# A change to a kernel

A Trainium2 kernel in raw Bass. Each change is traced through the code before it is run; then its result is given, and at the end why.

## The inputs

The reference program's inputs, by name, type and shape:

~~~text
x: float32 [2, 256, 128]
ctx_1024: float32 [2, 512, 128]
L0_attn_w_qkv: float32 [16, 3, 128, 64]
L0_attn_w_o: float32 [1024, 128]
L0_xattn_sim_alpha: float32 [1]
L0_xattn_sim_beta: float32 [1]
L0_ffn_W1: float32 [8, 128, 512]
L0_ffn_b1: float32 [8, 512]
L0_ffn_W2: float32 [8, 512, 128]
L0_ffn_b2: float32 [8, 128]
L0_ffn_Wr: float32 [128, 8]
L0_ffn_br: float32 [8]
~~~

## The kernel

This version passes the check below.

~~~python
from contextlib import ExitStack
import concourse.bass as bass
from concourse import mybir
F32 = mybir.dt.float32
F32R = mybir.dt.float32r
U32 = mybir.dt.uint32
ALU = mybir.AluOpType
ACT = mybir.ActivationFunctionType
AX_X = mybir.AxisListType.X
P = 128
EPS = 1e-5
def decoder_layer(nc, x, ctx, w_qkv, w_o, sim_alpha, sim_beta, W1, b1, W2, b2, Wr, br, out):
    B, S, D = x.shape
    H, _, _, N = w_qkv.shape
    K = ctx.shape[1]
    E, _, HID = W1.shape
    T = B * S
    TT = T // P
    QT = S // P
    KT = K // P
    PAIRS = H // 2
    STEPS = B * PAIRS
    UNITS = 2 * STEPS
    HC = HID // P
    CH = E * HC
    CP = CH // 2
    AHEAD = 2
    NQK, NP, NPT, NH, NW = 3, 3, 4, 6, 4
    SCALE = float(N) ** -0.5
    WALL = 3 * H * N
    assert D == P and N == 64 and S == 256 and B == 2 and K == 512 and HID == 512 and HC % 2 == 0
    with ExitStack() as stack:
        def sb(name, shape, dt=F32):
            return stack.enter_context(nc.sbuf_tensor(name, shape, dt))
        def sem(name):
            return stack.enter_context(nc.semaphore(name))
        ident = sb("ident", [P, P])
        ones = sb("ones", [P, 2])
        iota_k = sb("iota_k", [P, K])
        xr = sb("xr", [P, TT, D])
        ctx_sb = sb("ctx_sb", [P, B * KT, D])
        ctxT = sb("ctxT", [P, B, K])
        wqkv = sb("wqkv", [P, 3, H * N])
        whi = sb("whi", [P, WALL], F32R)
        wlo = sb("wlo", [P, WALL], F32R)
        wo = sb("wo", [P, PAIRS, D])
        ab = sb("ab", [P, 2])
        nab = sb("nab", [P, 4])
        wraw = sb("wraw", [P, NW, HID])
        w1hi = sb("w1hi", [P, E, HID], F32R)
        w1lo = sb("w1lo", [P, E, HID], F32R)
        w2hi = sb("w2hi", [P, E, HC, D], F32R)
        w2lo = sb("w2lo", [P, E, HC, D], F32R)
        b1s = sb("b1s", [P, CH])
        b1r = sb("b1r", [CH, P])
        b2s = sb("b2s", [E, D])
        wr = sb("wr", [P, E])
        brb = sb("brb", [P, E])
        stats = sb("stats", [P, 3, TT, 6])
        mv = sb("mv", [P, 3, TT, 2])
        vare = sb("vare", [P, 3, TT])
        half = sb("half", [P, TT])
        rstd = sb("rstd", [P, 3, TT])
        xn = sb("xn", [P, TT, D])
        xThi = sb("xThi", [P, T], F32R)
        xTlo = sb("xTlo", [P, T], F32R)
        v = sb("v", [P, TT, H * N])
        qk = sb("qk", [P, NQK, 2, 2 * S], F32R)
        kB = sb("kB", [P, NQK, 2, S], F32R)
        nmax = sb("nmax", [P, UNITS, QT])
        den = sb("den", [P, UNITS, QT])
        rden = sb("rden", [P, UNITS, QT])
        probs = sb("probs", [P, NP, QT, S])
        probsT = sb("probsT", [P, NPT, QT, S])
        oT = sb("oT", [P, 2, S])
        xnT = sb("xnT", [P, T])
        expn = sb("expn", [P, QT, K])
        top8 = sb("top8", [P, TT, 8])
        idx8 = sb("idx8", [P, TT, 8], U32)
        idxf = sb("idxf", [P, TT])
        mask = sb("mask", [P, QT, K], F32R)
        ones_r = sb("ones_r", [P, 2], F32R)
        smax = sb("smax", [P, TT])
        xm = sb("xm", [P, QT, D])
        xmhi = sb("xmhi", [P, QT, D], F32R)
        xmlo = sb("xmlo", [P, QT, D], F32R)
        th = sb("th", [P, QT, K])
        cnt1 = sb("cnt1", [P, B, KT])
        rcnt = sb("rcnt", [P, B, KT])
        outk = sb("outk", [P, KT, D])
        lg = sb("lg", [P, TT, E])
        lg8 = sb("lg8", [P, TT, 8])
        lsh = sb("lsh", [P, TT, E])
        lex = sb("lex", [P, TT, E])
        keep = sb("keep", [P, TT, E])
        wun = sb("wun", [P, TT, E])
        wsum = sb("wsum", [P, TT])
        wrec = sb("wrec", [P, TT])
        wgt = sb("wgt", [P, TT, E])
        wgtT = sb("wgtT", [E, T])
        wide = v[:, 0:2].rearrange("p t (e s) -> p (t e) s", s=S)
        wrow = v[0:1, 2:4].rearrange("p t (e s) -> p (t e) s", s=S)
        accT = probs[:, 0].rearrange("p t s -> p (t s)")
        term = oT
        def hidden_full(n):
            return wqkv[:, :, :].rearrange("p a n -> p (a n)")[:, n % NH * 2 * S:(n % NH + 1) * 2 * S]\
                .rearrange("p (c s) -> p c s", c=2)
        def hidden_half(which, n):
            at = n % NH * 2 * S
            return which[:, at:at + 2 * S].rearrange("p (c s) -> p c s", c=2)
        bank = [stack.enter_context(nc.psum_tensor(f"bank{n}", [P, 512], F32)) for n in range(8)]
        bank_scores, bank_turned = bank[0:2], bank[2:4]
        bank_proj, bank_o, bank_out, bank_m = bank[4:8]
        bank_expert = [bank_o, bank_proj]
        def proj_bank(s):
            return bank_turned[1] if s == 1 else bank_proj
        def ring(n):
            return bank[n % 4][:, :]
        ld_x, ld_w, ld_ctx, ld_wo, ld_ab, ld_small, ld_b1 = (
            sem(n) for n in ("ld_x", "ld_w", "ld_ctx", "ld_wo", "ld_ab", "ld_small", "ld_b1"))
        ld_x = [sem(f"ld_x{b}") for b in range(B)]
        ld_w = [sem(f"ld_w{n}") for n in range(6)]
        ld_e = [sem(f"ld_e{n}") for n in range(2 * E)]
        stored = sem("stored")
        identity_ready = sem("identity_ready")
        zeroed = sem("zeroed")
        iota_ready = sem("iota_ready")
        const_ready = sem("const_ready")
        whi_ready = sem("whi_ready")
        wlo_ready = sem("wlo_ready")
        ehi_ready = sem("ehi_ready")
        elo_ready = sem("elo_ready")
        stat_done = sem("stat_done")
        var_ready = sem("var_ready")
        rstd_ready = sem("rstd_ready")
        norm_ready = sem("norm_ready")
        xT_psum = sem("xT_psum")
        xThi_ready = sem("xThi_ready")
        xTlo_ready = sem("xTlo_ready")
        ctxT_psum = sem("ctxT_psum")
        ctxT_ready = sem("ctxT_ready")
        b1T_psum = sem("b1T_psum")
        b1_ready = sem("b1_ready")
        x2nT_ready = sem("x2nT_ready")
        x3nT_ready = sem("x3nT_ready")
        x3_split = sem("x3_split")
        v_psum = sem("v_psum")
        v_ready = sem("v_ready")
        proj_psum = sem("proj_psum")
        proj_hi = sem("proj_hi")
        proj_lo = sem("proj_lo")
        swapped = [sem(f"swapped{n}") for n in range(NQK)]
        scores_ready = sem("scores_ready")
        max_ready = sem("max_ready")
        exp_ready = sem("exp_ready")
        rden_ready = sem("rden_ready")
        probs_ready = sem("probs_ready")
        pT_psum = sem("pT_psum")
        pT_ready = sem("pT_ready")
        av_done = sem("av_done")
        oT_ready = sem("oT_ready")
        out_done = sem("out_done")
        x1_ready = sem("x1_ready")
        sim_psum = sem("sim_psum")
        expn_ready = sem("expn_ready")
        tanh_ready = sem("tanh_ready")
        sim_ready = sem("sim_ready")
        sT_psum = sem("sT_psum")
        sT_ready = sem("sT_ready")
        xm_ready = sem("xm_ready")
        cnt_psum = sem("cnt_psum")
        cnt_read = sem("cnt_read")
        agg_psum = sem("agg_psum")
        outk_ready = sem("outk_ready")
        xout_psum = sem("xout_psum")
        x2_ready = sem("x2_ready")
        logit_psum = sem("logit_psum")
        shift_ready = sem("shift_ready")
        lexp_ready = sem("lexp_ready")
        wgt_ready = sem("wgt_ready")
        wgtT_psum = sem("wgtT_psum")
        wgtT_ready = sem("wgtT_ready")
        h_psum = sem("h_psum")
        h_ready = sem("h_ready")
        h_hi_even = sem("h_hi_even")
        h_hi_odd = sem("h_hi_odd")
        h_lo = sem("h_lo")
        eo_psum = sem("eo_psum")
        eo_read = sem("eo_read")
        bias_psum = sem("bias_psum")
        acc_ready = sem("acc_ready")
        gathered = sem("gathered")
        wide_ready = sem("wide_ready")
        sum_ready = sem("sum_ready")
        back_psum = sem("back_psum")
        final = sem("final")
        x_t = x.rearrange("b (t p) d -> p (b t) d", p=P)
        out_t = out.rearrange("b (t p) d -> p (b t) d", p=P)
        HALF = H * N // 2
        WPIECES = [(0, 0), (1, 0), (2, 0), (2, 1), (0, 1), (1, 1)]
        VPIECES = [(0, 0), (1, 0), (0, 1), (1, 1), (2, 0), (3, 0), (2, 1), (3, 1)]
        def wcols(a, first, count):
            return slice(a * H * N + first, a * H * N + first + count)
        NORMS = [(0, 0), (0, 1), (1, 0), (2, 0), (1, 1), (2, 1)]
        block = stack.enter_context(nc.Block())
        @block.sync
        def _(sp):
            def piece(n):
                a, h2 = WPIECES[n]
                sp.dma_start(wqkv[:, a, h2 * HALF:(h2 + 1) * HALF].rearrange("p (h n) -> p h n", n=N),
                             w_qkv[h2 * H // 2:(h2 + 1) * H // 2, a].rearrange("h d n -> d h n")).then_inc(ld_w[n], 16)
            def expert(n):
                if n >= NW:
                    sp.wait_ge(elo_ready, n - NW + 1)
                src = W1[n] if n < E else W2[n - E].rearrange("(c p) d -> p c d", p=P)
                dst = wraw[:, n % NW] if n < E else wraw[:, n % NW].rearrange("p (c d) -> p c d", d=D)
                sp.dma_start(dst, src).then_inc(ld_e[n], 16)
            sp.dma_start(xr[:, 0:QT], x_t[:, 0:QT]).then_inc(ld_x[0], 16)
            for n in range(6):
                piece(n)
            sp.dma_start(wo[:, :, :], w_o.rearrange("(c p) d -> p c d", p=P)).then_inc(ld_wo, 16)
            for n in range(NW):
                expert(n)
            sp.dma_start(ctx_sb[:, :, :], ctx.rearrange("b (c p) d -> p (b c) d", p=P)).then_inc(ld_ctx, 16)
            sp.dma_start(ab[:, 0:1], sim_alpha.partition_broadcast(P)).then_inc(ld_ab, 16)
            sp.dma_start(ab[:, 1:2], sim_beta.partition_broadcast(P)).then_inc(ld_ab, 16)
            sp.dma_start(b1r[:, :], b1.rearrange("e (c p) -> (e c) p", p=P)).then_inc(ld_b1, 16)
            sp.dma_start(b2s[:, :], b2).then_inc(ld_small, 16)
            sp.dma_start(wr[:, :], Wr).then_inc(ld_small, 16)
            sp.dma_start(brb[:, :], br.partition_broadcast(P)).then_inc(ld_small, 16)
            for s in range(STEPS):
                sp.wait_ge(proj_lo, s + 1)
                sp.dma_start(kB[0:N, s % NQK].bitcast(F32), qk[N:P, s % NQK, :, S:2 * S].bitcast(F32)).then_inc(swapped[s % NQK], 16)
                sp.dma_start(kB[N:P, s % NQK].bitcast(F32), qk[0:N, s % NQK, :, S:2 * S].bitcast(F32)).then_inc(swapped[s % NQK], 16)
                if NW + s < 2 * E:
                    expert(NW + s)
            for b in range(B):
                sp.wait_ge(wgtT_ready, b + 1)
                sp.wait_ge(av_done, STEPS)
                if b:
                    sp.wait_ge(wide_ready, b)
                sp.dma_start(wrow, wgtT[:, b * S:(b + 1) * S]).then_inc(gathered, 16)
            for b in range(B):
                sp.wait_ge(final, b + 1)
                sp.dma_start(out_t[:, b * QT:(b + 1) * QT], xr[:, b * QT:(b + 1) * QT]).then_inc(stored, 16)
            sp.wait_ge(stored, 16 * B)
        @block.gpsimd
        def _(pool):
            def split(n):
                pool.wait_ge(ld_e[n], 16)
                hi = w1hi[:, n] if n < E else w2hi[:, n - E].rearrange("p c d -> p (c d)")
                lo = w1lo[:, n] if n < E else w2lo[:, n - E].rearrange("p c d -> p (c d)")
                nc.gpsimd.tensor_copy(hi, wraw[:, n % NW]).then_inc(ehi_ready, 1)
                pool.wait_ge(ehi_ready, n + 1)
                nc.gpsimd.tensor_tensor(lo, wraw[:, n % NW], hi.bitcast(F32), ALU.subtract).then_inc(elo_ready, 1)
            def root(m):
                n, b = NORMS[m]
                pool.wait_ge(var_ready, m + 1)
                nc.gpsimd.tensor_tensor(rstd[:, n, b * QT:(b + 1) * QT], vare[:, n, b * QT:(b + 1) * QT],
                                        half[:, 0:QT], ALU.pow).then_inc(rstd_ready, 1)
            def widen(b):
                pool.wait_ge(gathered, 16 * (b + 1))
                if b:
                    pool.wait_ge(eo_read, b * E)
                nc.gpsimd.partition_broadcast(wide[:, :, :].rearrange("p e s -> p (e s)"),
                                              wrow.rearrange("p e s -> p (e s)")).then_inc(wide_ready, 1)
            nc.gpsimd.memset(ident[:, :], 0.0).then_inc(zeroed, 1)
            nc.gpsimd.memset(half[:, :], -0.5).then_inc(const_ready, 1)
            nc.gpsimd.memset(ones[:, :], 1.0).then_inc(const_ready, 1)
            pool.wait_ge(zeroed, 1)
            nc.gpsimd.affine_select(out=ident[:, :], in_=ident[:, :], compare_op=ALU.not_equal, fill=1.0,
                                    base=0, pattern=[[-1, P]], channel_multiplier=1).then_inc(identity_ready, 1)
            pool.wait_ge(const_ready, 2)
            root(0)
            root(1)
            nc.gpsimd.iota(iota_k[:, :], [[1, K]], base=0, channel_multiplier=0,
                           allow_small_or_imprecise_dtypes=True).then_inc(iota_ready, 1)
            for n in range(2 * E):
                split(n)
            root(2)
            root(3)
            widen(0)
            root(4)
            root(5)
            widen(1)
        @block.scalar
        def _(act):
            act.dma_start(xr[:, QT:TT], x_t[:, QT:TT]).then_inc(ld_x[1], 16)
            def weights_hi(n):
                act.wait_ge(ld_w[n], 16)
                a, h2 = WPIECES[n]
                nc.scalar.activation(whi[:, wcols(a, h2 * HALF, HALF)], wqkv[:, a, h2 * HALF:(h2 + 1) * HALF],
                                     ACT.Copy, scale=SCALE if a == 0 else 1.0).then_inc(whi_ready, 1)
            def xT_hi(b):
                act.wait_ge(xT_psum, b + 1)
                nc.scalar.activation(xThi[:, b * S:(b + 1) * S], bank_m[:, 0:S], ACT.Copy).then_inc(xThi_ready, 1)
            def copy_v(n):
                act.wait_ge(v_psum, n + 1)
                t, h2 = VPIECES[n]
                nc.scalar.activation(v[:, t, h2 * HALF:(h2 + 1) * HALF], bank_m[:, 0:HALF], ACT.Copy).then_inc(v_ready, 1)
            def high(s):
                act.wait_ge(proj_psum, s + 1)
                if s >= NQK:
                    act.wait_ge(scores_ready, 2 * (s - NQK) + 2)
                for hh in range(2):
                    r = slice(hh * N, (hh + 1) * N)
                    last = nc.scalar.activation(qk[r, s % NQK, hh], proj_bank(s)[r, :], ACT.Copy)
                last.then_inc(proj_hi, 1)
            def exponentials(u):
                act.wait_ge(max_ready, u + 1)
                if u >= NP:
                    act.wait_ge(pT_psum, u - NP + 1)
                for t in range(QT):
                    last = nc.scalar.activation(probs[:, u % NP, t], bank_scores[u % 2][:, t * S:(t + 1) * S], ACT.Exp,
                                                bias=nmax[:, u, t:t + 1], accum_out=den[:, u, t:t + 1])
                last.then_inc(exp_ready, 1)
            def copy_turned(u):
                act.wait_ge(pT_psum, u + 1)
                if u >= NPT:
                    act.wait_ge(av_done, (u - NPT) // 2 + 1)
                nc.scalar.activation(probsT[:, u % NPT].rearrange("p c s -> p (c s)"), bank_turned[u % 2][:, :],
                                     ACT.Copy).then_inc(pT_ready, 1)
            def copy_x2nT(b):
                act.wait_ge(xT_psum, (3, 5)[b])
                nc.scalar.activation(xnT[:, b * S:(b + 1) * S], bank_m[:, 0:S], ACT.Copy).then_inc(x2nT_ready, 1)
            def similarity(t):
                act.wait_ge(const_ready, 3)
                act.wait_ge(sim_psum, t + 1)
                if t >= QT:
                    act.wait_ge(xout_psum, 1)
                nc.scalar.activation(expn[:, t % QT], bank_m[:, :], ACT.Exp, scale=nab[:, 0:1],
                                     bias=nab[:, 1:2]).then_inc(expn_ready, 1)
                nc.scalar.activation(th[:, t % QT], bank_m[:, :], ACT.Tanh, scale=nab[:, 2:3],
                                     bias=nab[:, 3:4]).then_inc(tanh_ready, 1)
            def copy_sT(t):
                act.wait_ge(sT_psum, t + 1)
                act.wait_ge(xm_ready, t + 1)
                nc.scalar.activation(expn[:, t % QT], bank_m[:, :], ACT.Copy).then_inc(sT_ready, 1)
            def copy_x3nT(b):
                act.wait_ge(xT_psum, (4, 6)[b])
                nc.scalar.activation(xnT[:, b * S:(b + 1) * S], bank_m[:, 0:S], ACT.Copy).then_inc(x3nT_ready, 1)
            def router_exp(b):
                act.wait_ge(shift_ready, b + 1)
                nc.scalar.activation(lex[:, b * QT:(b + 1) * QT], lsh[:, b * QT:(b + 1) * QT], ACT.Exp).then_inc(lexp_ready, 1)
            def gelu(n):
                b, c = n // CP, n % CP
                if n == 0:
                    act.wait_ge(b1_ready, 1)
                act.wait_ge(h_psum, n + 1)
                if n >= NH:
                    act.wait_ge(h_lo, n - NH + 1)
                for i in range(2):
                    last = nc.scalar.activation(hidden_full(n)[:, i], ring(n)[:, i * S:(i + 1) * S], ACT.Gelu,
                                                bias=b1s[:, 2 * c + i:2 * c + i + 1])
                last.then_inc(h_ready, 1)
            def gelu_hi(n):
                act.wait_ge(h_ready, n + 1)
                if n >= NH:
                    act.wait_ge(eo_psum, (n - NH) // 2 + 1)
                nc.scalar.activation(hidden_half(whi, n), hidden_full(n), ACT.Copy).then_inc(h_hi_odd, 1)
            xT_hi(0)
            weights_hi(0)
            weights_hi(1)
            high(0)
            xT_hi(1)
            weights_hi(2)
            high(1)
            for i in range(UNITS + 8):
                if i % 2 == 0 and i >= 2 and i // 2 - 1 + AHEAD < STEPS:
                    high(i // 2 - 1 + AHEAD)
                if i < UNITS:
                    exponentials(i)
                if i < 3:
                    weights_hi(3 + i)
                if 0 <= i - 2 < UNITS:
                    copy_turned(i - 2)
                if i < 8:
                    copy_v(i)
                if i == 23:
                    copy_x2nT(0)
                if i == 24:
                    similarity(0)
                if i == 25:
                    similarity(1)
                if i == 26:
                    copy_sT(0)
                if i == 27:
                    copy_sT(1)
                if i == 32:
                    copy_x3nT(0)
                if i == 34:
                    router_exp(0)
            for n in range(2 * CP + 6):
                if n < 2 * CP:
                    gelu(n)
                    if n % 2 == 1:
                        gelu_hi(n)
                if n == 1:
                    copy_x2nT(1)
                if n == 2:
                    similarity(2)
                if n == 3:
                    similarity(3)
                if n == 4:
                    copy_sT(2)
                if n == 5:
                    copy_sT(3)
                if n == 10:
                    copy_x3nT(1)
                if n == 12:
                    router_exp(1)
        @block.tensor
        def _(pe):
            def turn_tiles(m, src):
                b = NORMS[m][1]
                if m == 1:
                    pe.wait_ge(xTlo_ready, 1)
                for g in range(QT):
                    pe.wait_ge(norm_ready, m * QT + g + 1)
                    last = nc.tensor.transpose(bank_m[:, g * P:(g + 1) * P], src[:, b * QT + g], ident[:, :])
                last.then_inc(xT_psum, 1)
            def three(dst, lhs, rhs, first=True, last=True):
                nc.tensor.matmul(dst, lhs[0], rhs[0], start=first, stop=False)
                nc.tensor.matmul(dst, lhs[0], rhs[1], start=False, stop=False)
                return nc.tensor.matmul(dst, lhs[1], rhs[0], start=False, stop=last)
            def project_v(n):
                t, h2 = VPIECES[n]
                if n == 0:
                    pe.wait_ge(xTlo_ready, 2)
                    pe.wait_ge(wlo_ready, 3)
                if n == 2:
                    pe.wait_ge(wlo_ready, 4)
                if n >= 1:
                    pe.wait_ge(v_ready, n)
                cols = wcols(2, h2 * HALF, HALF)
                tok = slice(t * P, (t + 1) * P)
                three(bank_m[:, 0:HALF], (xThi[:, tok], xTlo[:, tok]), (whi[:, cols], wlo[:, cols])).then_inc(v_psum, 1)
            def project(s):
                b, j = s // PAIRS, s % PAIRS
                if s == 0:
                    pe.wait_ge(xTlo_ready, 1)
                if s == PAIRS:
                    pe.wait_ge(xTlo_ready, 2)
                pe.wait_ge(wlo_ready, 2 if j < PAIRS // 2 else 6)
                if s >= 2:
                    pe.wait_ge(proj_lo, s)
                tok = slice(b * S, (b + 1) * S)
                for a in range(2):
                    cols = wcols(a, j * P, P)
                    last = three(proj_bank(s)[:, a * S:(a + 1) * S], (whi[:, cols], wlo[:, cols]),
                                 (xThi[:, tok], xTlo[:, tok]))
                last.then_inc(proj_psum, 1)
            def scores(u):
                s, hh = u // 2, u % 2
                if hh == 0:
                    pe.wait_ge(proj_lo, s + 1)
                    pe.wait_ge(swapped[s % NQK], 32 * (s // NQK + 1))
                if u >= 2:
                    pe.wait_ge(exp_ready, u - 1)
                for t in range(QT):
                    lhs = qk[:, s % NQK, hh, t * P:(t + 1) * P]
                    dst = bank_scores[u % 2][:, t * S:(t + 1) * S]
                    nc.tensor.matmul(dst, lhs, qk[:, s % NQK, hh, S:2 * S], start=True, stop=False)
                    last = nc.tensor.matmul(dst, lhs, kB[:, s % NQK, hh], start=False, stop=True)
                last.then_inc(scores_ready, 1)
            def turn(u):
                pe.wait_ge(probs_ready, u + 1)
                if u >= 2:
                    pe.wait_ge(pT_ready, u - 1)
                for c in range(QT):
                    for t in range(QT):
                        last = nc.tensor.transpose(bank_turned[u % 2][:, c * S + t * P:c * S + (t + 1) * P],
                                                   probs[:, u % NP, t, c * P:(c + 1) * P], ident[:, :])
                last.then_inc(pT_psum, 1)
            def attend(s):
                b, j = s // PAIRS, s % PAIRS
                pe.wait_ge(pT_ready, 2 * s + 2)
                pe.wait_ge(v_ready, 4 * b + (2 if j < PAIRS // 2 else 4))
                if s >= 1:
                    pe.wait_ge(oT_ready, s)
                for c in range(QT):
                    for hh in range(2):
                        h = 2 * j + hh
                        last = nc.tensor.matmul(bank_o[hh * N:(hh + 1) * N, 0:S], v[:, b * QT + c, h * N:(h + 1) * N],
                                                probsT[:, (2 * s + hh) % NPT, c], start=(c == 0), stop=(c == QT - 1))
                last.then_inc(av_done, 1)
            def project_out(s):
                b, j = s // PAIRS, s % PAIRS
                if s == 0:
                    pe.wait_ge(ld_wo, 16)
                if s == PAIRS:
                    pe.wait_ge(x1_ready, 1)
                pe.wait_ge(oT_ready, s + 1)
                for g in range(QT):
                    last = nc.tensor.matmul(bank_out[:, g * P:(g + 1) * P], oT[:, s % 2, g * P:(g + 1) * P], wo[:, j],
                                            start=(j == 0 and g == 0), stop=(j == PAIRS - 1), skip_group_check=True)
                last.then_inc(out_done, 1)
            def turn_context(b):
                if b == 0:
                    pe.wait_ge(ld_ctx, 16)
                    pe.wait_ge(v_ready, 8)
                else:
                    pe.wait_ge(ctxT_ready, 1)
                for c in range(KT):
                    last = nc.tensor.transpose(bank_m[:, c * P:(c + 1) * P], ctx_sb[:, b * KT + c], ident[:, :])
                last.then_inc(ctxT_psum, 1)
            def turn_b1():
                pe.wait_ge(ld_b1, 16)
                pe.wait_ge(ctxT_ready, 2)
                nc.tensor.transpose(bank_m[:, 0:CH], b1r[:, :], ident[0:CH, 0:CH]).then_inc(b1T_psum, 1)
            def similarity(t):
                pe.wait_ge(x2nT_ready, t // QT + 1)
                if t % QT:
                    pe.wait_ge(tanh_ready, t)
                nc.tensor.matmul(bank_m[:, :], xnT[:, t * P:(t + 1) * P], ctxT[:, t // QT], start=True, stop=True)\
                    .then_inc(sim_psum, 1)
            def turn_similarity(t):
                pe.wait_ge(sim_ready, t + 1)
                pe.wait_ge(tanh_ready, (t // QT + 1) * QT)
                if t % QT:
                    pe.wait_ge(sT_ready, t)
                for c in range(KT):
                    last = nc.tensor.transpose(bank_m[:, c * P:(c + 1) * P], th[:, t % QT, c * P:(c + 1) * P], ident[:, :])
                last.then_inc(sT_psum, 1)
            def count(b):
                pe.wait_ge(xm_ready, QT * (b + 1))
                pe.wait_ge(sT_ready, QT * (b + 1))
                for c in range(KT):
                    for g in range(QT):
                        last = nc.tensor.matmul(bank_m[:, 2 * c:2 * c + 2], mask[:, g, c * P:(c + 1) * P], ones_r[:, :],
                                                start=(g == 0), stop=(g == QT - 1))
                last.then_inc(cnt_psum, 1)
            def aggregate(b):
                pe.wait_ge(cnt_read, b + 1)
                for c in range(KT):
                    for g in range(QT):
                        m = mask[:, g, c * P:(c + 1) * P]
                        nc.tensor.matmul(bank_m[:, c * D:(c + 1) * D], m, xmhi[:, g], start=(g == 0), stop=False)
                        last = nc.tensor.matmul(bank_m[:, c * D:(c + 1) * D], m, xmlo[:, g], start=False, stop=(g == QT - 1))
                last.then_inc(agg_psum, 1)
            def cross_out(b):
                pe.wait_ge(outk_ready, b + 1)
                for g in range(QT):
                    for c in range(KT):
                        last = nc.tensor.matmul(bank_m[:, g * P:(g + 1) * P], expn[:, g, c * P:(c + 1) * P], outk[:, c],
                                                start=(c == 0), stop=(c == KT - 1))
                last.then_inc(xout_psum, 1)
            def logits(b):
                pe.wait_ge(x3nT_ready, b + 1)
                pe.wait_ge(ld_small, 48)
                for g in range(QT):
                    t = b * QT + g
                    last = nc.tensor.matmul(bank_m[:, g * E:(g + 1) * E], xnT[:, t * P:(t + 1) * P], wr[:, :],
                                            start=True, stop=True)
                last.then_inc(logit_psum, 1)
            def turn_weights(b):
                pe.wait_ge(wgt_ready, b + 1)
                for g in range(QT):
                    last = nc.tensor.transpose(bank_m[0:E, g * P:(g + 1) * P], wgt[:, b * QT + g], ident[:, :])
                last.then_inc(wgtT_psum, 1)
            def biases(b):
                pe.wait_ge(wgtT_ready, b + 1)
                nc.tensor.matmul(bank_m[:, 0:S], b2s[:, :], wgtT[:, b * S:(b + 1) * S], start=True, stop=True)\
                    .then_inc(bias_psum, 1)
            def hidden(n):
                b, c = n // CP, n % CP
                if c == 0:
                    pe.wait_ge(x3_split, b + 1)
                if n >= 4:
                    pe.wait_ge(h_ready, n - 3)
                if b == 0:
                    pe.wait_ge(elo_ready, c // 2 + 1)
                tok = slice(b * S, (b + 1) * S)
                for i in range(2):
                    e, cols = c // 2, slice((c % 2 * 2 + i) * P, (c % 2 * 2 + i + 1) * P)
                    last = three(ring(n)[:, i * S:(i + 1) * S], (w1hi[:, e, cols], w1lo[:, e, cols]),
                                 (xThi[:, tok], xTlo[:, tok]))
                last.then_inc(h_psum, 1)
            def expert_out(n):
                b, e = n // E, n % E
                pe.wait_ge(h_lo, 2 * n + 2)
                if b == 0:
                    pe.wait_ge(elo_ready, E + e + 1)
                if n >= 2:
                    pe.wait_ge(eo_read, n - 1)
                for c in range(HC):
                    p = 2 * n + c // 2
                    last = three(bank_expert[n % 2][:, 0:S], (w2hi[:, e, c], w2lo[:, e, c]),
                                 (hidden_half(whi, p)[:, c % 2], hidden_half(wlo, p)[:, c % 2]),
                                 first=(c == 0), last=(c == HC - 1))
                last.then_inc(eo_psum, 1)
            def turn_back(b):
                pe.wait_ge(sum_ready, b + 1)
                for g in range(QT):
                    last = nc.tensor.transpose(bank_m[:, g * P:(g + 1) * P], accT[:, b * S + g * P:b * S + (g + 1) * P],
                                               ident[:, :])
                last.then_inc(back_psum, 1)
            pe.wait_ge(identity_ready, 1)
            turn_tiles(0, xn)
            project(0)
            turn_tiles(1, xn)
            project(1)
            for i in range(UNITS + 8):
                if i < UNITS:
                    scores(i)
                if i == 0:
                    project_v(0)
                if 0 <= i - 2 < UNITS:
                    turn(i - 2)
                if i % 2 == 0 and 0 <= i - 4 < UNITS:
                    attend((i - 4) // 2)
                if i % 2 == 0 and 0 <= i - 6 < UNITS:
                    project_out((i - 6) // 2)
                if i % 2 == 1 and i // 2 + AHEAD < STEPS:
                    project(i // 2 + AHEAD)
                if 1 <= i < 8:
                    project_v(i)
                if i in (10, 12):
                    turn_context((i - 10) // 2)
                if i == 14:
                    turn_b1()
                if i == 23:
                    turn_tiles(2, xn)
                if i == 24:
                    similarity(0)
                if i == 25:
                    similarity(1)
                if i == 26:
                    turn_similarity(0)
                if i == 27:
                    turn_similarity(1)
                if i == 28:
                    count(0)
                if i == 29:
                    aggregate(0)
                if i == 30:
                    cross_out(0)
                if i == 32:
                    turn_tiles(3, xn)
                if i == 33:
                    logits(0)
                if i == 35:
                    turn_weights(0)
                if i == 36:
                    biases(0)
            for n in range(2 * CP + 6):
                if n < 2 * CP:
                    hidden(n)
                if n % 2 == 1 and 0 <= n - 3 < 2 * CP:
                    expert_out((n - 3) // 2)
                if n == CP + 4:
                    turn_back(0)
                if n == 1:
                    turn_tiles(4, xn)
                if n == 2:
                    similarity(2)
                if n == 3:
                    similarity(3)
                if n == 4:
                    turn_similarity(2)
                if n == 5:
                    turn_similarity(3)
                if n == 6:
                    count(1)
                if n == 7:
                    aggregate(1)
                if n == 8:
                    cross_out(1)
                if n == 10:
                    turn_tiles(5, xn)
                if n == 11:
                    logits(1)
                if n == 13:
                    turn_weights(1)
                if n == 14:
                    biases(1)
            turn_back(1)
        @block.vector
        def _(dve):
            steps = [0]
            def done(ins):
                steps[0] += 1
                ins.then_inc(stat_done, 1)
                return steps[0]
            def after(step):
                dve.wait_ge(stat_done, step)
            def layernorm_stats(m, src):
                n, b = NORMS[m]
                for t in range(b * QT, (b + 1) * QT):
                    s = done(nc.vector.bn_stats(stats[:, n, t], src[:, t]))
                after(s)
                for t in range(b * QT, (b + 1) * QT):
                    s = done(nc.vector.bn_aggr(mv[:, n, t], stats[:, n, t]))
                after(s)
                nc.vector.tensor_scalar(vare[:, n, b * QT:(b + 1) * QT], mv[:, n, b * QT:(b + 1) * QT, 1], EPS, None,
                                        ALU.add).then_inc(var_ready, 1)
            def layernorm_apply(m, src, dst):
                n, b = NORMS[m]
                dve.wait_ge(rstd_ready, m + 1)
                for t in range(b * QT, (b + 1) * QT):
                    nc.vector.tensor_scalar(dst[:, t], src[:, t], mv[:, n, t, 0:1], rstd[:, n, t:t + 1],
                                            ALU.subtract, ALU.mult).then_inc(norm_ready, 1)
            def weights_lo(n):
                a, h2 = WPIECES[n]
                dve.wait_ge(ld_w[n], 16)
                dve.wait_ge(whi_ready, n + 1)
                cols = wcols(a, h2 * HALF, HALF)
                nc.vector.scalar_tensor_tensor(out=wlo[:, cols], in0=wqkv[:, a, h2 * HALF:(h2 + 1) * HALF],
                                               scalar=SCALE if a == 0 else 1.0, in1=whi[:, cols].bitcast(F32),
                                               op0=ALU.mult, op1=ALU.subtract).then_inc(wlo_ready, 1)
            def xT_lo(b):
                dve.wait_ge(xThi_ready, b + 1)
                tok = slice(b * S, (b + 1) * S)
                nc.vector.tensor_tensor(xTlo[:, tok], bank_m[:, 0:S], xThi[:, tok].bitcast(F32),
                                        ALU.subtract).then_inc(xTlo_ready, 1)
            def low(s):
                dve.wait_ge(proj_hi, s + 1)
                for hh in range(2):
                    r, o = slice(hh * N, (hh + 1) * N), slice((1 - hh) * N, (2 - hh) * N)
                    last = nc.vector.tensor_tensor(qk[o, s % NQK, hh], proj_bank(s)[r, :], qk[r, s % NQK, hh].bitcast(F32),
                                                   ALU.subtract)
                last.then_inc(proj_lo, 1)
            def row_max(u):
                dve.wait_ge(scores_ready, u + 1)
                nc.vector.tensor_reduce(nmax[:, u], bank_scores[u % 2].rearrange("p (t s) -> p t s", s=S), AX_X, ALU.max,
                                        negate=True).then_inc(max_ready, 1)
            def normalise(u):
                dve.wait_ge(exp_ready, u + 1)
                nc.vector.reciprocal(rden[:, u], den[:, u]).then_inc(rden_ready, 1)
                dve.wait_ge(rden_ready, u + 1)
                for t in range(QT):
                    last = nc.vector.tensor_scalar(probs[:, u % NP, t], probs[:, u % NP, t], rden[:, u, t:t + 1], None,
                                                   ALU.mult)
                last.then_inc(probs_ready, 1)
            def copy_o(s):
                dve.wait_ge(av_done, s + 1)
                if s >= 2:
                    dve.wait_ge(out_done, s - 1)
                nc.vector.tensor_copy(oT[:, s % 2], bank_o[:, 0:S]).then_inc(oT_ready, 1)
            def residual(b):
                dve.wait_ge(out_done, PAIRS * (b + 1))
                g = slice(b * QT, (b + 1) * QT)
                nc.vector.tensor_tensor(xr[:, g], bank_out[:, 0:S].rearrange("p (t d) -> p t d", d=D), xr[:, g],
                                        ALU.add).then_inc(x1_ready, 1)
                dve.wait_ge(x1_ready, b + 1)
            def add_normalised(b, m):
                g = slice(b * QT, (b + 1) * QT)
                dve.wait_ge(norm_ready, QT * (m + 1))
                return done(nc.vector.tensor_tensor(xr[:, g], xr[:, g], xn[:, g], ALU.add))
            def choose(t):
                g = t % QT
                dve.wait_ge(expn_ready, t + 1)
                after(done(nc.vector.tensor_scalar(expn[:, g], expn[:, g], -1.0, -1.0, ALU.mult, ALU.add)))
                after(done(nc.vector.max(top8[:, t], expn[:, g])))
                after(done(nc.vector.max_index(idx8[:, t], top8[:, t], expn[:, g])))
                done(nc.vector.tensor_copy(idxf[:, t:t + 1], idx8[:, t, 0:1]))
                after(done(nc.vector.reciprocal(smax[:, t:t + 1], top8[:, t, 0:1])))
                if t >= QT:
                    dve.wait_ge(agg_psum, 1)
                dve.wait_ge(iota_ready, 1)
                nc.vector.tensor_scalar(mask[:, g], iota_k[:, :], idxf[:, t:t + 1], None, ALU.is_equal)
                s = done(nc.vector.tensor_scalar(xm[:, g], xn[:, t], smax[:, t:t + 1], -1.0, ALU.mult, ALU.mult))
                after(s)
                after(done(nc.vector.tensor_copy(xmhi[:, g], xm[:, g])))
                nc.vector.tensor_tensor(xmlo[:, g], xm[:, g], xmhi[:, g].bitcast(F32), ALU.subtract).then_inc(xm_ready, 1)
            def sigmoid(t):
                dve.wait_ge(tanh_ready, t + 1)
                nc.vector.tensor_scalar(th[:, t % QT], th[:, t % QT], 0.5, 0.5, ALU.mult, ALU.add).then_inc(sim_ready, 1)
            def read_counts(b):
                dve.wait_ge(cnt_psum, b + 1)
                nc.vector.tensor_scalar(cnt1[:, b], bank_m[:, 0:2 * KT].rearrange("p (c o) -> p c o", o=2)[:, :, 0], 1.0,
                                        None, ALU.add).then_inc(cnt_read, 1)
                dve.wait_ge(cnt_read, b + 1)
                return done(nc.vector.reciprocal(rcnt[:, b], cnt1[:, b]))
            def context_rows(b, s_rcnt):
                dve.wait_ge(agg_psum, b + 1)
                if b:
                    dve.wait_ge(xout_psum, b)
                s = done(nc.vector.tensor_tensor(outk[:, :, :], bank_m[:, :].rearrange("p (c d) -> p c d", d=D),
                                                 ctx_sb[:, b * KT:(b + 1) * KT], ALU.add))
                after(max(s, s_rcnt))
                nc.vector.tensor_tensor(outk[:, :, :], outk[:, :, :], rcnt[:, b].unsqueeze(2).to_broadcast([P, KT, D]),
                                        ALU.mult).then_inc(outk_ready, 1)
            def cross_residual(b, s_xs):
                g = slice(b * QT, (b + 1) * QT)
                dve.wait_ge(xout_psum, b + 1)
                after(s_xs)
                nc.vector.tensor_tensor(xr[:, g], bank_m[:, 0:S].rearrange("p (t d) -> p t d", d=D), xr[:, g],
                                        ALU.add).then_inc(x2_ready, 1)
                dve.wait_ge(x2_ready, b + 1)
            def split_x3(b):
                tok = slice(b * S, (b + 1) * S)
                dve.wait_ge(x3nT_ready, b + 1)
                after(done(nc.vector.tensor_copy(xThi[:, tok], xnT[:, tok])))
                nc.vector.tensor_tensor(xTlo[:, tok], xnT[:, tok], xThi[:, tok].bitcast(F32), ALU.subtract)\
                    .then_inc(x3_split, 1)
            def router_shift(b):
                g = slice(b * QT, (b + 1) * QT)
                dve.wait_ge(logit_psum, b + 1)
                dve.wait_ge(ld_small, 48)
                after(done(nc.vector.tensor_tensor(lg[:, g], bank_m[:, 0:QT * E].rearrange("p (t e) -> p t e", e=E),
                                                   brb[:, :].unsqueeze(1).to_broadcast([P, QT, E]), ALU.add)))
                for t in range(b * QT, (b + 1) * QT):
                    s = done(nc.vector.max(lg8[:, t], lg[:, t]))
                after(s)
                nc.vector.tensor_tensor(lsh[:, g], lg[:, g], lg8[:, g, 0:1].to_broadcast([P, QT, E]),
                                        ALU.subtract).then_inc(shift_ready, 1)
                return done(nc.vector.tensor_tensor(keep[:, g], lg[:, g], lg8[:, g, 1:2].to_broadcast([P, QT, E]), ALU.is_ge))
            def router_weights(b, s_keep):
                g = slice(b * QT, (b + 1) * QT)
                dve.wait_ge(lexp_ready, b + 1)
                after(s_keep)
                after(done(nc.vector.tensor_tensor(wun[:, g], lex[:, g], keep[:, g], ALU.mult)))
                after(done(nc.vector.tensor_reduce(wsum[:, g], wun[:, g], AX_X, ALU.add)))
                after(done(nc.vector.reciprocal(wrec[:, g], wsum[:, g])))
                nc.vector.tensor_tensor(wgt[:, g], wun[:, g], wrec[:, g].unsqueeze(2).to_broadcast([P, QT, E]),
                                        ALU.mult).then_inc(wgt_ready, 1)
            def copy_wgtT(b):
                dve.wait_ge(wgtT_psum, b + 1)
                nc.vector.tensor_copy(wgtT[:, b * S:(b + 1) * S], bank_m[0:E, 0:S]).then_inc(wgtT_ready, 1)
            def start_sum(b):
                dve.wait_ge(bias_psum, b + 1)
                nc.vector.tensor_copy(accT[:, b * S:(b + 1) * S], bank_m[:, 0:S]).then_inc(acc_ready, 1)
            def hidden_hi(n):
                dve.wait_ge(h_ready, n + 1)
                if n >= NH:
                    dve.wait_ge(eo_psum, (n - NH) // 2 + 1)
                nc.vector.tensor_copy(hidden_half(whi, n), hidden_full(n)).then_inc(h_hi_even, 1)
            def hidden_lo(n):
                dve.wait_ge(h_hi_odd if n % 2 else h_hi_even, n // 2 + 1)
                nc.vector.tensor_tensor(hidden_half(wlo, n), hidden_full(n), hidden_half(whi, n).bitcast(F32),
                                        ALU.subtract).then_inc(h_lo, 1)
            def add_expert(n):
                b, e = n // E, n % E
                tok = slice(b * S, (b + 1) * S)
                dve.wait_ge(eo_psum, n + 1)
                if e == 0:
                    dve.wait_ge(wide_ready, b + 1)
                nc.vector.tensor_tensor(term[:, n % 2], bank_expert[n % 2][:, 0:S], wide[:, e, :], ALU.mult)\
                    .then_inc(eo_read, 1)
                dve.wait_ge(eo_read, n + 1)
                dve.wait_ge(acc_ready, b * E + e + 1)
                nc.vector.tensor_tensor(accT[:, tok], accT[:, tok], term[:, n % 2], ALU.add).then_inc(
                    acc_ready if e < E - 1 else sum_ready, 1)
            def finish(b):
                g = slice(b * QT, (b + 1) * QT)
                dve.wait_ge(back_psum, b + 1)
                nc.vector.tensor_tensor(xr[:, g], bank_m[:, 0:S].rearrange("p (t d) -> p t d", d=D), xr[:, g],
                                        ALU.add).then_inc(final, 1)
            dve.wait_ge(ld_x[0], 16)
            layernorm_stats(0, xr)
            layernorm_apply(0, xr, xn)
            xT_lo(0)
            dve.wait_ge(ld_x[1], 16)
            layernorm_stats(1, xr)
            weights_lo(0)
            weights_lo(1)
            layernorm_apply(1, xr, xn)
            low(0)
            xT_lo(1)
            weights_lo(2)
            low(1)
            dve.wait_ge(const_ready, 2)
            nc.vector.tensor_copy(ones_r[:, :], ones[:, :])
            for i in range(UNITS + 8):
                if i < UNITS:
                    row_max(i)
                if i < 3:
                    weights_lo(3 + i)
                if i % 2 == 0 and i >= 2 and i // 2 - 1 + AHEAD < STEPS:
                    low(i // 2 - 1 + AHEAD)
                if i == 8:
                    dve.wait_ge(ld_ab, 32)
                    nc.vector.tensor_scalar(nab[:, 0:2], ab[:, :], -1.0, None, ALU.mult)
                    nc.vector.tensor_scalar(nab[:, 2:4], ab[:, :], 0.5, None, ALU.mult).then_inc(const_ready, 1)
                if 0 <= i - 1 < UNITS:
                    normalise(i - 1)
                if i % 2 == 1 and 0 <= i - 5 < UNITS:
                    copy_o((i - 5) // 2)
                if i in (11, 13):
                    dve.wait_ge(ctxT_psum, (i - 11) // 2 + 1)
                    nc.vector.tensor_copy(ctxT[:, (i - 11) // 2], bank_m[:, :]).then_inc(ctxT_ready, 1)
                if i == 15:
                    dve.wait_ge(b1T_psum, 1)
                    nc.vector.tensor_copy(b1s[:, :], bank_m[:, 0:CH]).then_inc(b1_ready, 1)
                if i == 22:
                    residual(0)
                    layernorm_stats(2, xr)
                    layernorm_apply(2, xr, xn)
                if i == 23:
                    s_xs = add_normalised(0, 2)
                if i == 25:
                    sigmoid(0)
                    choose(0)
                if i == 26:
                    sigmoid(1)
                    choose(1)
                if i == 28:
                    s_rcnt = read_counts(0)
                if i == 29:
                    context_rows(0, s_rcnt)
                if i == 30:
                    cross_residual(0, s_xs)
                    layernorm_stats(3, xr)
                if i == 31:
                    layernorm_apply(3, xr, xn)
                if i == 32:
                    split_x3(0)
                if i == 33:
                    s_keep = router_shift(0)
                if i == 34:
                    router_weights(0, s_keep)
                if i == 35:
                    copy_wgtT(0)
                if i == 36:
                    start_sum(0)
            for n in range(2 * CP + 6):
                if n < 2 * CP:
                    if n % 2 == 0:
                        hidden_hi(n)
                    hidden_lo(n)
                if n % 2 == 0 and 0 <= n - 4 < 2 * CP:
                    add_expert((n - 4) // 2)
                if n == CP + 4:
                    finish(0)
                if n == 0:
                    residual(1)
                    layernorm_stats(4, xr)
                    layernorm_apply(4, xr, xn)
                if n == 1:
                    s_xs = add_normalised(1, 4)
                if n == 3:
                    sigmoid(2)
                    choose(2)
                if n == 4:
                    sigmoid(3)
                    choose(3)
                if n == 6:
                    s_rcnt = read_counts(1)
                if n == 7:
                    context_rows(1, s_rcnt)
                if n == 8:
                    cross_residual(1, s_xs)
                    layernorm_stats(5, xr)
                if n == 9:
                    layernorm_apply(5, xr, xn)
                if n == 10:
                    split_x3(1)
                if n == 11:
                    s_keep = router_shift(1)
                if n == 12:
                    router_weights(1, s_keep)
                if n == 13:
                    copy_wgtT(1)
                if n == 14:
                    start_sum(1)
            finish(1)
_INS = ["x", "ctx_1024", "L0_attn_w_qkv", "L0_attn_w_o", "L0_xattn_sim_alpha", "L0_xattn_sim_beta",
        "L0_ffn_W1", "L0_ffn_b1", "L0_ffn_W2", "L0_ffn_b2", "L0_ffn_Wr", "L0_ffn_br"]
def kernel(**inputs):
    import numpy as np
    import concourse.bacc as bacc
    from concourse.bass_utils import run_bass_kernel_spmd
    nc = bacc.Bacc("TRN2", target_bir_lowering=False, num_devices=1)
    arrays, args = {}, []
    for name in _INS:
        a = np.ascontiguousarray(inputs[name])
        arrays[name] = a
        args.append(nc.dram_tensor(name, a.shape, mybir.dt.from_np(a.dtype), kind="ExternalInput").ap())
    out = nc.dram_tensor("out", inputs["x"].shape, F32, kind="ExternalOutput").ap()
    decoder_layer(nc, *args, out)
    r = run_bass_kernel_spmd(nc, [arrays], core_ids=[0])
    return r.results[0]["out"]
~~~

## The check

Each version is built for the chip and then run in the instruction-level simulator with its race detector on. The run must end, and the outputs must be finite and agree with the reference within bounds. A version can fail by a data race, a semaphore race, a deadlock, NaN or inf, wrong values, a read of memory that it has not written, or a refusal by the build. The simulator fills memory that was never written with NaN and refuses most reads of bytes that still belong to an earlier tile. The race detector takes semaphore waits and drains, with what follows from them, as order. Queue order serves between TensorE's matmuls and transposes, except in the row-tile case below; on another engine it does not order a compute instruction's write after an earlier compute instruction's read, whatever the distance. It also counts as data races, when nothing orders them, two engines on one PSUM bank and 32-partition quadrant, reads included; two matmuls from different row tiles of one tiling mode into one bank and quadrant; and two Pool instructions in which different Q7 cores both read or both write the same 16 partitions, the cores being counted from each operand's start partition. A wait on an engine's compute instruction covers its earlier compute instructions. Most reads of SBUF or PSUM bytes last written under another tensor's name are refused, padding included.

## Change 1, to the kernel above

~~~diff
--- before.py
+++ after.py
@@ -218,22 +218,28 @@
             sp.dma_start(xr[:, 0:QT], x_t[:, 0:QT]).then_inc(ld_x[0], 16)
             for n in range(6):
                 piece(n)
-            sp.dma_start(wo[:, :, :], w_o.rearrange("(c p) d -> p c d", p=P)).then_inc(ld_wo, 16)
-            for n in range(NW):
-                expert(n)
-            sp.dma_start(ctx_sb[:, :, :], ctx.rearrange("b (c p) d -> p (b c) d", p=P)).then_inc(ld_ctx, 16)
-            sp.dma_start(ab[:, 0:1], sim_alpha.partition_broadcast(P)).then_inc(ld_ab, 16)
-            sp.dma_start(ab[:, 1:2], sim_beta.partition_broadcast(P)).then_inc(ld_ab, 16)
-            sp.dma_start(b1r[:, :], b1.rearrange("e (c p) -> (e c) p", p=P)).then_inc(ld_b1, 16)
-            sp.dma_start(b2s[:, :], b2).then_inc(ld_small, 16)
-            sp.dma_start(wr[:, :], Wr).then_inc(ld_small, 16)
-            sp.dma_start(brb[:, :], br.partition_broadcast(P)).then_inc(ld_small, 16)
             for s in range(STEPS):
                 sp.wait_ge(proj_lo, s + 1)
                 sp.dma_start(kB[0:N, s % NQK].bitcast(F32), qk[N:P, s % NQK, :, S:2 * S].bitcast(F32)).then_inc(swapped[s % NQK], 16)
                 sp.dma_start(kB[N:P, s % NQK].bitcast(F32), qk[0:N, s % NQK, :, S:2 * S].bitcast(F32)).then_inc(swapped[s % NQK], 16)
-                if NW + s < 2 * E:
-                    expert(NW + s)
+                if s == 1:
+                    sp.dma_start(wo[:, :, :], w_o.rearrange("(c p) d -> p c d", p=P)).then_inc(ld_wo, 16)
+                if 1 <= s <= NW:
+                    expert(s - 1)
+                if s == 2:
+                    sp.dma_start(ctx_sb[:, :, :], ctx.rearrange("b (c p) d -> p (b c) d", p=P)).then_inc(ld_ctx, 16)
+                if s == 3:
+                    sp.dma_start(ab[:, 0:1], sim_alpha.partition_broadcast(P)).then_inc(ld_ab, 16)
+                    sp.dma_start(ab[:, 1:2], sim_beta.partition_broadcast(P)).then_inc(ld_ab, 16)
+                if s == 4:
+                    sp.dma_start(b1r[:, :], b1.rearrange("e (c p) -> (e c) p", p=P)).then_inc(ld_b1, 16)
+                    sp.dma_start(b2s[:, :], b2).then_inc(ld_small, 16)
+                if s == 5:
+                    sp.dma_start(wr[:, :], Wr).then_inc(ld_small, 16)
+                    sp.dma_start(brb[:, :], br.partition_broadcast(P)).then_inc(ld_small, 16)
+                if NW < s:
+                    expert(s - 1)
+            expert(2 * E - 1)
             for b in range(B):
                 sp.wait_ge(wgtT_ready, b + 1)
                 sp.wait_ge(av_done, STEPS)
@@ -366,10 +372,10 @@
             weights_hi(2)
             high(1)
             for i in range(UNITS + 8):
-                if i % 2 == 0 and i >= 2 and i // 2 - 1 + AHEAD < STEPS:
-                    high(i // 2 - 1 + AHEAD)
                 if i < UNITS:
                     exponentials(i)
+                if i % 2 == 0 and i // 2 + AHEAD < STEPS:
+                    high(i // 2 + AHEAD)
                 if i < 3:
                     weights_hi(3 + i)
                 if 0 <= i - 2 < UNITS:
@@ -603,6 +609,8 @@
             for i in range(UNITS + 8):
                 if i < UNITS:
                     scores(i)
+                if i % 2 == 0 and i // 2 + AHEAD < STEPS:
+                    project(i // 2 + AHEAD)
                 if i == 0:
                     project_v(0)
                 if 0 <= i - 2 < UNITS:
@@ -611,8 +619,6 @@
                     attend((i - 4) // 2)
                 if i % 2 == 0 and 0 <= i - 6 < UNITS:
                     project_out((i - 6) // 2)
-                if i % 2 == 1 and i // 2 + AHEAD < STEPS:
-                    project(i // 2 + AHEAD)
                 if 1 <= i < 8:
                     project_v(i)
                 if i in (10, 12):
@@ -850,11 +856,11 @@
             dve.wait_ge(ld_x[0], 16)
             layernorm_stats(0, xr)
             layernorm_apply(0, xr, xn)
+            weights_lo(0)
             xT_lo(0)
+            weights_lo(1)
             dve.wait_ge(ld_x[1], 16)
             layernorm_stats(1, xr)
-            weights_lo(0)
-            weights_lo(1)
             layernorm_apply(1, xr, xn)
             low(0)
             xT_lo(1)
@@ -867,14 +873,14 @@
                     row_max(i)
                 if i < 3:
                     weights_lo(3 + i)
-                if i % 2 == 0 and i >= 2 and i // 2 - 1 + AHEAD < STEPS:
-                    low(i // 2 - 1 + AHEAD)
                 if i == 8:
                     dve.wait_ge(ld_ab, 32)
                     nc.vector.tensor_scalar(nab[:, 0:2], ab[:, :], -1.0, None, ALU.mult)
                     nc.vector.tensor_scalar(nab[:, 2:4], ab[:, :], 0.5, None, ALU.mult).then_inc(const_ready, 1)
                 if 0 <= i - 1 < UNITS:
                     normalise(i - 1)
+                if i % 2 == 1 and i // 2 + AHEAD < STEPS:
+                    low(i // 2 + AHEAD)
                 if i % 2 == 1 and 0 <= i - 5 < UNITS:
                     copy_o((i - 5) // 2)
                 if i in (11, 13):
~~~

### Trace

1. The hunks in order.
   - Sync queue: the loads of `wo`, `ctx_sb`, `ab`, `b1r`, `b2s`, `wr`, `brb` and the `expert(n)` loads (`wraw`, `ld_e`) move into or behind `for s in range(STEPS)`. `expert(2 * E - 1)` now follows the loop.
   - Scalar queue: `high` moves after `exponentials`, with index `i // 2 + AHEAD` on even i (`qk`, `proj_hi`).
   - Tensor queue: `project(i // 2 + AHEAD)` moves from odd i to even i, after `scores(i)` (bank 4, `proj_psum`).
   - Vector prologue: `weights_lo(0)` and `weights_lo(1)` surround `xT_lo(0)` (`wlo`, `xTlo`).
   - Vector loop: `low` moves to odd i, after `normalise(i - 1)` (`qk`, `proj_lo`).

2. Sizes. `hidden_full` uses six slots of 512 columns in `wqkv`, so 3*H*64 must be at least 3072 and H at least 16. `residual(0)` at i=22 needs `out_done` PAIRS. `project_out(PAIRS-1)` stands at i=2*(PAIRS-1)+6, and `turn_tiles(2, xn)` at PE i=23 needs that residual, so PAIRS is at most 9; the printed shape of `L0_attn_w_qkv`, [16, 3, 128, 64], makes it 8. Hence H=16, STEPS=16, UNITS=32, HALF=512. `wide` holds 2*1024/256 = 8 rows, filled from `wgtT` of E rows, so E=8, with 16 expert loads.

3. Prologue on Vector. Does `weights_lo(0)` before `xT_lo(0)` block? It waits `whi_ready` 1. Scalar issues `xT_hi(0)`, `weights_hi(0)`, `weights_hi(1)`, and `xT_hi(0)` needs only `xT_psum` 1 from `turn_tiles(0)`, fed by `layernorm_apply(0)`, which is earlier. `project(0)` then finds `wlo_ready` 2 and `xTlo_ready` 1. `layernorm_stats(1)` later raises `var_ready` to 2 for `root(1)`. Nothing here waits on a later Vector line.

4. First trips of the projection pipeline. PE i=0: `scores(0)`, then `project(2)`, which waits `wlo_ready` 2 (j=2 < 4) and `proj_lo` 2, both raised before the Vector loop. Scalar i=0: `exponentials(0)`, `high(2)` on `proj_psum` 3. Vector i=1: `low(2)` on `proj_hi` 3. PE i=2: `project(3)` waits `proj_lo` 3, raised at Vector i=1. PE i=4: `project(4)` has j=4 and waits `wlo_ready` 6. `weights_lo(5)` is at Vector i=2, and its `whi_ready` 6 comes from Scalar i=2 after `high(3)`. These trips complete.

5. Could the earlier `high(s)` overwrite `qk` under a reader? It waits `scores_ready` 2*(s-3)+2. For i=4, s=4, that is 4, covering `scores(2)` and `scores(3)`, both issued by PE i=3. Those scores waited on `swapped`, so the swap DMAs have finished reading the slot too. `low(s)` follows through `proj_hi`. For `kB`, the same chain orders the next swap after the scores. Closed.

6. Banks. Step 1 projects into bank 3, which `turn(1)` writes at i=3. `project(2)`, earlier in the PE queue, has waited `proj_lo` 2, so `low(1)` has read bank 3. Bank 4 is reused only after `proj_lo` s, which covers the reads by `high(s-1)` and `low(s-1)`. No conflict arises.

7. Small loads. `wo` goes out at s=1, after `proj_lo` 2, and is needed at PE i=6. `ctx_sb` goes out at s=2, needed at i=10. `ab` goes out at s=3 on `proj_lo` 4, raised at Vector i=3, before the `ld_ab` wait at i=8. `b1r` goes out at s=4, raised at i=5, needed at i=14. `ld_small` is complete at s=5, long before `logits(0)` at i=33. Each reader keeps its wait.

8. Expert loads, by slot. s=1..4 issue `expert(0)`..`expert(3)`; s=5..15 issue `expert(4)`..`expert(14)`; `expert(15)` follows. `expert(4)` waits `elo_ready` 1, from `split(0)`, whose load left at s=1. `expert(15)` waits `elo_ready` 12. Slot reuse in `wraw` is guarded and no load waits on a later load.

9. Who waits for the last split? The GpSimd queue runs `for n in range(2 * E): split(n)` and only then `root(2)`. A sequencer stopped in a wait does not reach later instructions, so `rstd_ready` 3 needs `split(15)` past `pool.wait_ge(ld_e[n], 16)`, hence `expert(15)` issued by Sync. Before the change that was at `NW + s` = 15, so s=11, needing `proj_lo` 12. The old `low(11)` stood at i=20, before i=22.

10. The same chain now. `expert(15)` stands after the s loop, whose last trip runs `sp.wait_ge(proj_lo, s + 1)` with s=15, so `proj_lo` must be 16. `low(15)` is issued when `i // 2 + AHEAD` is 15 with i odd: Vector i=27. At Vector i=22 the queue runs `residual(0)`, `layernorm_stats(2, xr)`, `layernorm_apply(2, xr, xn)`, the last starting with `dve.wait_ge(rstd_ready, m + 1)`, value 3. By then the latest `low` issued is at i=21: 10+2 = 12, so `proj_lo` is 13.

11. Is there another source for the values? `proj_lo` is incremented only in `low`, `rstd_ready` only in `root`, and `ld_e[15]` only in `expert(15)`. With `proj_lo` at 13, Sync finishes s=12, having issued `expert(11)`, and stops at s=13 waiting for 14. GpSimd finishes `split(11)` and stops at `ld_e[12]`. Vector stays at `rstd_ready` 3. `low(13)` is at i=23, behind that wait. The cycle is Vector, GpSimd, Sync, Vector, independent of timing.

12. Weighing. The pipeline reshuffle keeps its orders, and no earlier race or unwritten read was found. The cycle at Vector i=22 is met on every schedule: the second normalisation waits for a root queued behind all weight splits, whose loads wait for projections queued behind that normalisation. The forecast is that the run stops there without finishing.

Verdict before the run: it deadlocks (chance of passing: 2 in 100).

### Result

The version deadlocked.

~~~text
DeadlockException: Deadlock detected!
simulate(): machine quiescent with 29 timeline(s) still parked — deadlock:
  core 0 I-127: parked on SemWait { wait: SyncWait { sync_type: semaphore, id: 158, ant_name: Some("proj_lo"), wait_mode: sem_ge_imm, wait_value: Some(14), wait_reg: None }, receive_overhead_ns: 0 }
  core 0 I-1313: parked on SemWait { wait: SyncWait { sync_type: semaphore, id: 143, ant_name: Some("norm_ready"), wait_mode: sem_ge_imm, wait_value: Some(5), wait_reg: None }, receive_overhead_ns: 29 }
  core 0 I-219: parked on SemWait { wait: SyncWait { sync_type: semaphore, id: 127, ant_name: Some("ld_e12"), wait_mode: sem_ge_imm, wait_value: Some(16), wait_reg: None }, receive_overhead_ns: 35 }
[cut]
~~~

## Trying a fix

Steps 9 to 11 found this: `proj_lo` 14 is Sync at s=13, `ld_e12` 16 is `split(12)`, `norm_ready` 5 is `turn_tiles(2, xn)`. A repair must issue `expert(15)` by s=12, as `proj_lo` is 13 then; paired late loads supply that, ending at s=10.

~~~diff
--- before.py
+++ after.py
@@ -238,7 +238,7 @@
                     sp.dma_start(wr[:, :], Wr).then_inc(ld_small, 16)
                     sp.dma_start(brb[:, :], br.partition_broadcast(P)).then_inc(ld_small, 16)
-                if NW < s:
-                    expert(s - 1)
-            expert(2 * E - 1)
+                if NW < s and 2 * s - 5 < 2 * E:
+                    expert(2 * s - 6)
+                    expert(2 * s - 5)
             for b in range(B):
                 sp.wait_ge(wgtT_ready, b + 1)
~~~

Trips s=5 to 10 issue `expert(4)` to `expert(15)` once each, in order. The last pair needs `proj_lo` 11, from `low(10)` at Vector i=17, before i=22. Each load still waits `elo_ready` n-3, raised by splits whose loads went out earlier, so Sync can be delayed but not locked. The remaining risk is a race hidden by the stop in the moved projection stages; their waits cover slots and banks, so it weighs little. Chance of passing: 93 in 100.

The patched version passed the check.

The pass confirms that the run ends and the moved projection stages are clean in the check; the patched version was not run on a chip. The patch cures the cycle. It gives up one load per trip: s=5 to 10 carry two, so later swaps queue behind more `elo_ready` waits. "A repair must issue `expert(15)` by s=12" is too strong: by the queues, `root(2)` could instead stand before `split(12)`, which was not run.

## Why change 1 failed

The rule comes from the code: a wait must not depend, through other queues, on an instruction queued behind it. Before the change, the last expert load needed no projection later than that of `low(11)`, which Vector issues ahead of its second normalisation. A chip would hang too: the Trainium skill's page "Debugging Trainium Hangs" names unsatisfiable semaphore waits as a cause. No chip run is shown.

The trace in hindsight. The forecast was right, and steps 9 to 11 decided it. The failed run by itself does not test the closings in steps 5 to 8 as far as the end, but the patched version keeps the same `high`, `low`, `project` and small-load placement and passes. The trace named no second fault, and none showed.

To carry over. When loads move behind a loop's semaphore waits, find the last consumer loop that must drain before another queue's next step, and check that every wait in front of the last load, its own included, is met by an instruction queued before that step.
